# A change to a kernel

A Trainium2 kernel in raw Bass. Each change is traced through the code before it is run; then its result is given, and at the end why.

## The inputs

The reference program's inputs, by name, type and shape:

~~~text
x: float32 [32, 128, 128]
ctx_1024: float32 [32, 128, 128]
mask_BxSxS2_bf0: bool [32, 128, 128]
L0_attn_wq: float32 [1024, 128]
L0_attn_bq: float32 [1024]
L0_attn_wk: float32 [1024, 128]
L0_attn_bk: float32 [1024]
L0_attn_wv: float32 [1024, 128]
L0_attn_bv: float32 [1024]
L0_attn_wo: float32 [128, 1024]
L0_attn_bo: float32 [128]
L0_xattn_Wq: float32 [128, 128]
L0_xattn_bq: float32 [128]
L0_xattn_Wk: float32 [128, 128]
L0_xattn_bk: float32 [128]
L0_xattn_Wv: float32 [128, 128]
L0_xattn_bv: float32 [128]
L0_xattn_Wo: float32 [128, 128]
L0_xattn_bo: float32 [128]
L0_ffn_gamma: float32 [128]
L0_ffn_beta: float32 [128]
L0_ffn_Wr: float32 [128, 8]
L0_ffn_br: float32 [8]
L0_ffn_W1: float32 [8, 128, 512]
L0_ffn_b1: float32 [8, 512]
L0_ffn_W2: float32 [8, 512, 128]
L0_ffn_b2: float32 [8, 128]
L1_xattn_wq: float32 [128, 128]
L1_xattn_bq: float32 [128]
L1_xattn_wk: float32 [128, 128]
L1_xattn_bk: float32 [128]
L1_xattn_wv: float32 [128, 128]
L1_xattn_bv: float32 [128]
L1_xattn_wo: float32 [128, 128]
L1_xattn_bo: float32 [128]
L1_ffn_Wg: float32 [128, 16]
L1_ffn_bg: float32 [16]
L1_ffn_W1: float32 [16, 128, 512]
L1_ffn_b1: float32 [16, 512]
L1_ffn_W2: float32 [16, 512, 128]
L1_ffn_b2: float32 [16, 128]
~~~

## The kernel

This version passes the check below. Parts that the changes do not touch are left out, as marked.

~~~python
import concourse.bass as bass
from concourse import mybir
from contextlib import ExitStack
from dataclasses import dataclass
F32 = mybir.dt.float32
F16 = mybir.dt.float16
BF16 = mybir.dt.bfloat16
U32 = mybir.dt.uint32
I32 = mybir.dt.int32
U8 = mybir.dt.uint8
ALU = mybir.AluOpType
ACT = mybir.ActivationFunctionType
AX = mybir.AxisListType
P = 128
B = 32
S = 128
D = 128
H = 16
QUAD = 4
NQUAD = B // QUAD
UNITS = 4
HU = H // UNITS
LN_EPS = 1e-5
E0, E1 = 8, 16
F = 512
CAP1 = S * B // E1
WIDE = 256
TILES0 = 2 * S * B // WIDE + E0
RW = D + 2
SLOTS0 = E0 * S * B + (TILES0 - 2 * S * B // WIDE) * WIDE
SLOTS1 = E1 * CAP1
NSPLIT = 2
def hold(eng, s, value, held):
    eng.wait_ge(s, value)
    if not isinstance(value, int):
        eng.sem_inc(held, 1)
def release_semaphores(nc, sems):
    nc.clear_and_free_semaphores(sems)
    nc.all_engine_barrier()
@dataclass
class Mixture:
# ... lines 42 to 44 left out
    slots: object
    results: object
# ... lines 47 to 49 left out
    normed: bool
    early: int = 8
    ring: int = B
    rows: object = None
    w1h: object = None
    w1l: object = None
    w2h: object = None
    w2l: object = None
    b1p: object = None
    c2p: object = None
# ... lines 60 to 65 stand in the diff
def shared_mixture(nc, ctx, tag, w, k, slots, results, experts, top, tiles, normed):
    m = Mixture(tag=tag, w=w, k=k, slots=slots, results=results, E=experts, top=top, tiles=tiles, normed=normed)
    def sb(name, shape, dt=F32):
        return ctx.enter_context(nc.sbuf_tensor(f"{tag}_{name}", shape, dt))
    E = experts
    m.ring = 20 if normed else B
    m.rows = sb("rows", [P, top, m.ring, RW])
    m.w1h, m.w1l = sb("w1h", [P, m.early * F], F16), sb("w1l", [P, m.early * F], F16)
    m.w2h, m.w2l = sb("w2h", [P, m.early * F], F16), sb("w2l", [P, m.early * F], F16)
    m.b1p, m.c2p = sb("b1p", [P, E * F], F16), sb("c2p", [P, E * D], F16)
# ... lines 76 to 81 stand in the diff
    NU = B * UNITS
    ITEMS = ("ctxT", "k0", "k1", "k2", "k3", "xT", "q0", "q1", "q2", "q3", "v")
    NI = len(ITEMS)
    ITEM_SLOT = (-18, -17, -16, -14, -13, -11, -10, -8, -7, -5, -4)
    LOWS = NI - 1
    LA = 3
    NB = 4
    NXO = 4
    E, top, normed, planned, rows, RING = mix.E, mix.top, mix.normed, mix.planned, mix.rows, mix.ring
    mw, NSLOT = mix.w, mix.slots.shape[0]
    GROUPS = ((0, 8), (8, 8), (16, 4), (20, 4), (24, 4), (28, 4))
    NGRP, GMAX = len(GROUPS), 8
    TURN, LOGIT, RANK = (26, 29, 36) if normed else (23, 26, 33)
    APART = 4 // top
    REGION = S * B if planned else CAP1
# ... lines 97 to 100 left out
    NT, STEPS = mix.tiles, S * B // WIDE
    NF = F // P
    sems = []
    with ExitStack() as ctx:
        def sb(name, shape, dt=F32):
            return ctx.enter_context(nc.sbuf_tensor(f"{tag}_{name}", shape, dt))
        def many(name, count, shape, dt=F32):
            return [sb(f"{name}{i}", shape, dt) for i in range(count)]
        def sem(name):
            sems.append(nc.alloc_semaphore(f"{tag}_{name}"))
            return sems[-1]
        ident, identb = sb("ident", [P, P]), sb("identb", [P, P], BF16)
# ... lines 113 to 117 left out
        bias, low_rows, low_bias = sb("bias", [P, 2, UNITS]), sb("low_rows", [P, 2]), sb("low_bias", [P, 2, UNITS])
        vbias, vbias_b = sb("vbias", [P, 1]), sb("vbias_b", [P, P])
        obias, obias_v = sb("obias", [P, D]), sb("obias_v", [P, D])
        expo = sb("expo", [P, 2 * QUAD])
# ... lines 122 to 126 left out
        xh, xl, ch, cl = (sb(a, [P, QUAD * S], F16) for a in ("xh", "xl", "ch", "cl"))
        high = many("high", 2, [P, QUAD * S], F16)
        q = many("q", 2, [P, UNITS, QUAD * S], F16)
        krows = sb("krows", [P, UNITS, QUAD, S], F16)
        kblock = many("kblock", 2, [P, UNITS, QUAD, HU, S], F16)
# ... lines 132 to 134 left out
        turned = many("turned", 2, [P, UNITS * P])
# ... lines 136 to 138 left out
        NR = 2 if normed else 1
        mv = many("mv", 2, [P, QUAD, 2])
        rstd, nmr = many("rstd", 2, [P, NR, QUAD]), many("nmr", 2, [P, NR, QUAD])
        veps, nmean = sb("veps", [P, NR, QUAD]), sb("nmean", [P, 1, QUAD])
# ... lines 143 to 146 left out
        ids = sb("ids", [P, top, B], U32)
        rowsT = sb("rowsT", [P, QUAD * S])
# ... lines 149 to 159 left out
        send = sb("send", [P, B, top], U32)
# ... lines 161 to 163 left out
        if normed:
# ... lines 165 to 171 left out
        if planned:
            ebase, ebase_b = sb("ebase", [P, 1, E]), sb("ebase_b", [P, GMAX, E], BF16)
            steps, tile_no = sb("steps", [P, 1, STEPS]), sb("tile_no", [P, NT])
# ... lines 175 to 179 left out
        def ps(name):
            return ctx.enter_context(nc.psum_tensor(f"{tag}_{name}", [P, 512], F32))
# ... lines 182 to 185 left out
        s_ident, s_const, s_late = sem("const_ident"), sem("const_bias"), sem("const_late")
# ... lines 187 to 194 left out
        s_S, s_max, s_ST, s_exp = sem("scores_ps"), sem("max_done"), sem("scoresT_ps"), sem("exp_done")
# ... lines 196 to 198 left out
        s_oz, s_obh, s_obl, s_y, s_st, s_mv = (sem("obias_zero"), sem("obias_high"), sem("obias_low"), sem("y_sum"),
                                               sem("stats"), sem("variance"))
        s_half, s_rstd, s_ln = sem("rstd_half"), sem("rstd"), sem("ln_done")
        s_out = [sem(f"x_out{i}") for i in range(NXO)]
        s_rconst, s_rlate, s_k = sem("route_const"), sem("route_const_late"), sem("dve_step")
# ... lines 204 to 210 left out
        s_c, s_crow, s_c2h, s_c2l, s_c2p = (sem("const_ps"), sem("const_row"), sem("const_high"), sem("const_low"),
# ... lines 212 to 251 left out
        def wait(eng, s, value):
            if value > 0:
                eng.wait_ge(s, value)
# ... lines 255 to 268 left out
        def _(sp):
            def load(buf, sems_, frm, n):
                i = n % len(buf)
                sp.dma_start(buf[i][:], frm[QUAD * n:QUAD * n + QUAD].rearrange("b t d -> t b d")).then_inc(sems_[i], 16)
# ... lines 273 to 278 left out
            sp.dma_start(ident[:], k["ident"]).then_inc(s_ident, 16)
            load_weights("k")
            sp.dma_start(bias[:], w["bias"]).then_inc(s_const, 16)
            sp.dma_start(low_rows[:], k["low_rows"]).then_inc(s_const, 16)
# ... lines 283 to 286 left out
            for to, frm in ((identb[:], k["ident4"][:, 0:P]), (vbias[:], w["vbias"]), (expo[:], k["expo8"]),
                            (obias[:], w["obias"].partition_broadcast(P))):
                sp.dma_start(to, frm).then_inc(s_late, 16)
# ... lines 290 to 299 left out
            for t in range(FIRST, END):
# ... lines 301 to 318 left out
                if n is not None and n + 3 < NQUAD:
                    sp.wait_ge(s_y, 4 * n + 4)
                    load(xin, s_xin, src, n + 3)
                if t == -3:
                    for to, frm in rfirst:
                        sp.dma_start(to, frm).then_inc(s_rconst, 16)
                    for to, frm in rlate:
                        sp.dma_start(to, frm).then_inc(s_rlate, 16)
# ... lines 327 to 340 left out
            if normed:
                for i in range(NXO):
                    sp.wait_ge(s_out[i], 16 * (B // NXO))
# ... lines 344 to 350 left out
        def _(pe):
# ... lines 352 to 359 left out
            def emptied(i):
                if i < 0:
                    return
                _, what, n = work[i]
# ... lines 364 to 373 left out
            def item(i, what, n):
# ... lines 375 to 424 left out
                else:
                    a, c = what[0], slice(int(what[1]) * P, (int(what[1]) + 1) * P)
                    hi, lo = (ch, cl) if a == "k" else (xh, xl)
                    mm = three(out[:], wh[a][:, c], wl[a][:, c], hi[:], lo[:])
                mm.then_inc(s_item, 1)
            def scores(u):
# ... lines 431 to 443 left out
                nc.tensor.matmul(out[:], q[n % 2][:, g, b * S:(b + 1) * S],
                                 kblock[n % 2][:, g, b, :, :].rearrange("p j t -> p (j t)"),
                                 start=not masked, stop=True, skip_group_check=True).then_inc(s_S, 1)
# ... lines 447 to 471 left out
            def turn_back(row):
# ... lines 473 to 475 left out
                wait(pe, s_y, row)
# ... lines 477 to 479 left out
            def turn_att(row):
                pe.wait_ge(s_att, row + 1)
                nc.tensor.transpose(msc[:, 0:P], att[row % 2][:].rearrange("p h d -> p (h d)"), ident[:]).then_inc(s_aT, 1)
# ... lines 483 to 489 left out
            def constant_products():
# ... lines 491 to 501 left out
                mm.then_inc(s_c, 1)
# ... lines 503 to 527 left out
        def _(act):
# ... lines 529 to 531 left out
            def item(i, what, n):
# ... lines 533 to 547 left out
                else:
# ... lines 549 to 552 left out
                    nc.scalar.activation(high[m % 2][:], bank(i)[:], ACT.Identity, bias=low_bias[:, a, g:g + 1],
                                         scale=low_rows[:, a:a + 1]).then_inc(s_high, 1)
            def exp(u):
                act.wait_ge(s_ST, u + 1)
                wait(act, s_AV, u - 2)
                nc.scalar.activation(pt[u % 3][:], stp[u % 2][:], ACT.Exp, scale=scale).then_inc(s_exp, 1)
            def attended(row):
                act.wait_ge(s_AV, UNITS * (row + 1))
                wait(act, s_T4, row - 1)
                nc.scalar.copy(turned[row % 2][:], avp[:]).then_inc(s_ev, 1)
# ... lines 563 to 566 left out
            def norm(row):
                n, b = row // 4, row % 4
                act.wait_ge(s_rstd, n + 1)
                if normed:
                    wait(act, s_out[row % NXO], 16 * (row // NXO))
                    to = xout[row % NXO][:, 0, :]
                else:
                    to = rows[:, 0, row, 0:D]
                nc.scalar.activation(to, ysum[n % 2][:, b, :], ACT.Identity, scale=rstd[n % 2][:, 0, b:b + 1],
                                     bias=nmr[n % 2][:, 0, b:b + 1]).then_inc(s_ln, 1)
            def renorm(row):
# ... lines 578 to 580 left out
                nc.scalar.activation(xkeep[n % 2][:, b, :], ysum[n % 2][:, b, :], ACT.Identity,
                                     scale=rstd[n % 2][:, 1, b:b + 1], bias=nmr[n % 2][:, 1, b:b + 1]).then_inc(s_renorm, 1)
            def mask(n):
                act.wait_ge(s_min[n % 2], 16 * (n // 2 + 1))
                wait(act, s_S, 16 * (n - 1))
# ... lines 586 to 651 left out
        def _(pool):
# ... lines 653 to 673 left out
            def roots(n):
                i = n % 2
                pool.wait_ge(s_mv, 4 * n + 4)
# ... lines 677 to 683 left out
                nc.gpsimd.tensor_scalar(nmean[:, 0, :], mean, -1.0, None, ALU.mult).then_inc(s_half, 1)
# ... lines 685 to 688 left out
                nc.gpsimd.tensor_tensor(nmr[i][:], nmean[:].to_broadcast([P, NR, QUAD]), rstd[i][:], ALU.mult).then_inc(s_rstd, 1)
# ... lines 690 to 726 left out
        def _(dve):
            steps_done = [0]
            def link(ins):
                steps_done[0] += 1
                ins.then_inc(s_k, 1)
                dve.wait_ge(s_k, steps_done[0])
# ... lines 733 to 735 left out
            def item(i, what, n):
# ... lines 737 to 746 left out
                if what in ("ctxT", "xT"):
                    hi, lo = (ch, cl) if what == "ctxT" else (xh, xl)
                    nc.vector.tensor_tensor(lo[:], bank(i)[:], hi[:], ALU.subtract).then_inc(s_low, 1)
# ... lines 750 to 760 left out
            def peak(u):
                dve.wait_ge(s_S, u + 1)
# ... lines 763 to 765 left out
            def divide(row):
# ... lines 767 to 772 left out
                nc.vector.tensor_tensor(att[i][:], got[:, :, 0:DH], recip[i][:].unsqueeze(2).to_broadcast([P, H, DH]),
                                        ALU.mult).then_inc(s_att, 1)
# ... lines 775 to 777 left out
            def add(row):
# ... lines 779 to 784 left out
                nc.vector.tensor_tensor(ysum[n % 2][:, b, :], msc[:, P:2 * P], xin[n % 3][:, b, :], ALU.add).then_inc(s_y, 1)
                dve.wait_ge(s_y, row + 1)
                nc.vector.bn_stats(stats[row % 2][:], ysum[n % 2][:, b, :]).then_inc(s_st, 1)
                dve.wait_ge(s_st, row + 1)
                wait(dve, s_rstd, n - 1)
                nc.vector.bn_aggr(mv[n % 2][:, b, :], stats[row % 2][:]).then_inc(s_mv, 1)
# ... lines 791 to 841 left out
            def gates(g):
# ... lines 843 to 848 left out
                else:
                    link(nc.vector.reciprocal(gate(0), total[:, 0:size]))
                    nc.vector.tensor_tensor(gate(1), prob[:, 0:size, E], gate(0), ALU.mult).then_inc(s_gate, 1)
            def place_of(g):
# ... lines 853 to 865 left out
                else:
                    nc.vector.tensor_tensor(r, got_ranks, hot[0][:, 0:size, :], ALU.mult).then_inc(s_rank, 1)
# ... lines 868 to 877 left out
            def b1_low():
                dve.wait_ge(s_b1h, 2 if normed else 1)
# ... lines 880 to 898 left out
            def constant_rows():
                dve.wait_ge(s_c, 1)
# ... lines 901 to 911 left out
            dve.wait_ge(s_const, 16 * 2)
# ... lines 913 to 970 left out
    release_semaphores(nc, sems)
def own_attention_pass(nc, tag, src, dst, w, k, unused_slots, sums):
    HC = H // 2
    NU = B * UNITS
    PIECES = 2 * HC
    NF, NV = NQUAD * PIECES, NQUAD * 2 * QUAD
    AHEAD = 14
    NAT = 6
    NR = 3
    NQS = 3
    NXO = 4
    NST = 3
    sems = []
    with ExitStack() as ctx:
        def sb(name, shape, dt=F32):
            return ctx.enter_context(nc.sbuf_tensor(f"{tag}_{name}", shape, dt))
        def many(name, count, shape, dt=F32):
            return [sb(f"{name}{i}", shape, dt) for i in range(count)]
        def sem(name):
            sems.append(nc.alloc_semaphore(f"{tag}_{name}"))
            return sems[-1]
        ident, identb = sb("ident", [P, P]), sb("identb", [P, P], BF16)
# ... lines 993 to 999 left out
        bias = sb("bias", [P, 2, HC])
        vbias, vbias_b = sb("vbias", [P, HC]), sb("vbias_b", [P, HC, P])
        obias, obias4 = sb("obias", [P, D]), sb("obias4", [P, QUAD, D])
        expo = sb("expo", [P, 2])
# ... lines 1004 to 1014 left out
        ysum, stats, mv = many("ysum", 2, [P, D]), many("stats", 2, [P, 6]), many("mv", 2, [P, 2])
        veps, rstd = many("veps", 2, [P, 1]), many("rstd", 2, [P, 1])
# ... lines 1017 to 1020 left out
        def ps(name):
            return ctx.enter_context(nc.psum_tensor(f"{tag}_{name}", [P, 512], F32))
# ... lines 1023 to 1026 left out
        s_c = [sem(f"const{i}") for i in range(3)]
# ... lines 1028 to 1036 left out
        s_S, s_max, s_exp, s_rec, s_norm = (sem("scores_ps"), sem("max_done"), sem("exp_done"),
                                            sem("reciprocal"), sem("p_normed"))
        s_T, s_PT, s_AV, s_att, s_O = (sem("p_turned_ps"), sem("p_turned"), sem("attended_ps"),
                                       sem("attended"), sem("out_ps"))
        s_y, s_st, s_mv, s_rstd, s_ln = sem("y_sum"), sem("stats"), sem("variance"), sem("rstd"), sem("ln_done")
# ... lines 1042 to 1063 left out
        def wait(eng, s, value):
            if value > 0:
                eng.wait_ge(s, value)
# ... lines 1067 to 1070 left out
        def _(sp):
# ... lines 1072 to 1077 left out
            for to, frm in consts:
                sp.dma_start(to, frm).then_inc(s_c[0], 16)
            sp.dma_start(stage[1][:], w["k"]).then_inc(s_stage[1], 16)
            consts = [(tables[1][0][:], k["cosk"]), (tables[1][1][:], k["sink"]), (vbias[:], w["vbias"])]
            for to, frm in consts:
                sp.dma_start(to, frm).then_inc(s_c[1], 16)
# ... lines 1084 to 1087 left out
            for to, frm in consts:
                sp.dma_start(to, frm).then_inc(s_c[2], 16)
            load_x(1)
            for t in range(FIRST, LAST):
# ... lines 1092 to 1098 left out
                if 0 <= t < len(fills):
                    if t == 0:
                        sp.wait_ge(s_blank, 2)
                    to, frm = fills[t]
                    sp.dma_start(to, frm[:]).then_inc(s_fill, 16)
# ... lines 1104 to 1117 left out
            for i in range(NXO):
                sp.wait_ge(s_out[i], 16 * (B // NXO))
            sp.wait_ge(s_fill, 16 * len(fills))
        @block.tensor
        def _(pe):
# ... lines 1123 to 1126 left out
            def turn_x(n, t):
                pe.wait_ge(s_xin[n % 2], 16 * (n // 2 + 1))
                if n == 0:
                    pe.wait_ge(s_c[0], 16 * 4)
                wait(pe, s_xlo, n)
                wait(pe, s_y, outs_before(t))
# ... lines 1133 to 1136 left out
            def scores(u):
                n, b, g = unit(u)
                if u == 0:
                    pe.wait_ge(s_c[2], 16 * 4)
# ... lines 1141 to 1152 left out
                mm.then_inc(s_S, 1)
            def turn_p(u):
# ... lines 1155 to 1158 left out
                mm.then_inc(s_T, 1)
# ... lines 1160 to 1169 left out
            def values(i, t):
# ... lines 1171 to 1173 left out
                wait(pe, s_y, outs_before(t))
# ... lines 1175 to 1189 left out
            def out(row, t):
# ... lines 1191 to 1193 left out
                wait(pe, s_y, row)
# ... lines 1195 to 1224 left out
        def _(act):
# ... lines 1226 to 1233 left out
            def turned(u):
                act.wait_ge(s_T, u + 1)
                wait(act, s_AV, u - 1)
                nc.scalar.copy(pt[u % 2][:], ptp[u % 2][:]).then_inc(s_PT, 1)
            def exps(u):
# ... lines 1239 to 1241 left out
                for j in range(HU):
                    ins = nc.scalar.activation(p[i][:, j, :], scp[i][:, j * P:(j + 1) * P], ACT.Exp, scale=1.0,
                                               bias=negmax[i][:, j:j + 1], accum_out=total[i][:, j:j + 1])
                ins.then_inc(s_exp, 1)
            def qk_high(f):
                n, c, a = f // PIECES, f % PIECES // 2, f % 2
                act.wait_ge(s_qk, f + 1)
                wait(act, s_S, 16 * (n - 2) + (8 if c < 4 else 16))
# ... lines 1250 to 1284 left out
        def _(pool):
            def norm(u):
                i = u % 2
                pool.wait_ge(s_rec, u + 1)
                wait(pool, s_T, u - 1)
                nc.gpsimd.tensor_tensor(pn[i][:], p[i][:], recip[i][:].unsqueeze(2).to_broadcast([P, HU, P]), ALU.mult)\
                    .then_inc(s_norm, 1)
# ... lines 1292 to 1297 left out
            def residual(n):
# ... lines 1299 to 1301 left out
                wait(pool, s_y, 4 * (n - 1))
                nc.gpsimd.tensor_tensor(xres[n % 2][:], xin[n % 2][:], obias4[:], ALU.add).then_inc(s_res, 1)
            def root(row):
                pool.wait_ge(s_mv, row + 1)
# ... lines 1306 to 1308 left out
                nc.gpsimd.tensor_scalar(veps[i][:], mv[i][:, 1:2], LN_EPS, None, ALU.add).then_inc(s_rstd, 1)
                pool.wait_ge(s_rstd, 2 * row + 1)
                nc.gpsimd.tensor_tensor(rstd[i][:], veps[i][:], expo[:, 0:1], ALU.pow).then_inc(s_rstd, 1)
            nc.gpsimd.memset(unused[:], 1.0).then_inc(s_blank, 1)
            nc.gpsimd.memset(zeros[:], 0.0).then_inc(s_blank, 1)
            pool.wait_ge(s_c[2], 16 * 4)
# ... lines 1315 to 1325 left out
        def _(dve):
# ... lines 1327 to 1337 left out
            def peak(u):
                i = u % 2
                dve.wait_ge(s_S, u + 1)
# ... lines 1341 to 1343 left out
            def rotate(f):
# ... lines 1345 to 1348 left out
                nc.vector.scalar_tensor_tensor(out=crossed[i][:], in0=prj[f % 2][:], scalar=bias[:, a, c:c + 1],
                                               in1=tables[a][1][:], op0=ALU.add, op1=ALU.mult).then_inc(s_sin, 1)
                nc.vector.scalar_tensor_tensor(out=straight[i][:], in0=prj[f % 2][:], scalar=bias[:, a, c:c + 1],
                                               in1=tables[a][0][:], op0=ALU.add, op1=ALU.mult).then_inc(s_rot, 1)
# ... lines 1353 to 1357 left out
            def add(row):
# ... lines 1359 to 1361 left out
                nc.vector.tensor_tensor(ysum[row % 2][:], msc[:, 0:D], xres[row // 4 % 2][:, row % 4, :], ALU.add).then_inc(s_y, 1)
                dve.wait_ge(s_y, row + 1)
                nc.vector.bn_stats(stats[row % 2][:], ysum[row % 2][:]).then_inc(s_st, 1)
                dve.wait_ge(s_st, row + 1)
                nc.vector.bn_aggr(mv[row % 2][:], stats[row % 2][:]).then_inc(s_mv, 1)
            def norm(row):
                dve.wait_ge(s_rstd, 2 * row + 2)
                wait(dve, s_out[row % NXO], 16 * (row // NXO))
                nc.vector.tensor_scalar(xout[row % NXO][:, 0, :], ysum[row % 2][:], mv[row % 2][:, 0:1], rstd[row % 2][:], ALU.subtract, ALU.mult)\
                    .then_inc(s_ln, 1)
            split(0)
            low(0)
            dve.wait_ge(s_c[0], 16 * 4)
            dve.wait_ge(s_c[1], 16 * 3)
# ... lines 1376 to 1379 left out
            for t in range(FIRST + 1, LAST + 4):
# ... lines 1381 to 1393 left out
                if t == -AHEAD + 1:
                    dve.wait_ge(s_c[2], 16 * 4)
# ... lines 1396 to 1398 left out
                if done is not None:
                    norm(done)
                if row is not None:
                    add(row)
    release_semaphores(nc, sems)
def expert_pass(nc, mix, src, dst):
    tag, w, k, slots, results = mix.tag, mix.w, mix.k, mix.slots, mix.results
    E, NF, NT, W, top, normed, planned = mix.E, F // P, mix.tiles, WIDE, mix.top, mix.normed, mix.planned
    NW = W // P
    NSLOT = slots.shape[0]
    NRES = top * S * B
    FIRST_LATE, NS = 2 * mix.early, 2 * E
    NX = 8
    NY = 4
    NST = 6
    NGOT = 3
    sems = []
    with ExitStack() as ctx:
        def sb(name, shape, dt=F32):
            return ctx.enter_context(nc.sbuf_tensor(f"{tag}x_{name}", shape, dt))
        def sem(name):
            sems.append(nc.alloc_semaphore(f"{tag}x_{name}"))
            return sems[-1]
        def many(name, count, shape, dt=F32):
            return [sb(f"{name}{i}", shape, dt) for i in range(count)]
        def ps(name):
            return ctx.enter_context(nc.psum_tensor(f"{tag}x_{name}", [P, 512], F32))
        def wait(eng, s, value):
            if value > 0:
                eng.wait_ge(s, value)
        ident, expo4 = sb("ident", [P, P]), sb("expo4", [P, QUAD])
# ... lines 1430 to 1438 left out
        yo = many("yo", NY, [P, NW, D])
        if not normed:
            got, out = many("got", NGOT, [P, top, QUAD, D]), many("out", 2, [P, QUAD, D])
            stats, mv = many("stats", 2, [P, QUAD, 6]), many("mv", 2, [P, QUAD, 2])
            veps, rstd, nmean, nmr = (many(a, 2, [P, QUAD]) for a in ("veps", "rstd", "nmean", "nmr"))
# ... lines 1444 to 1447 left out
        s_const, s_expo, s_fill = sem("const"), sem("expo"), sem("filled")
# ... lines 1449 to 1451 left out
        s_H, s_hh, s_hl, s_Y, s_y = sem("hidden_ps"), sem("hidden_high"), sem("hidden_low"), sem("out_ps"), sem("out_sb")
        s_o = [sem(f"results_out{i}") for i in range(NY)]
        s_pos = sem("by_position")
        s_got = [sem(f"fetched{i}") for i in range(NGOT)]
        s_add, s_mv2, s_r2, s_out, s_st = (sem("sum_step"), sem("sum_variance"), sem("sum_rstd"), sem("sum_normed"),
                                           [sem(f"stored{i}") for i in range(2)])
        block = ctx.enter_context(nc.Block())
        def late_piece(n):
            e, second = divmod(n, 2)
            c, to = slice(e * F, (e + 1) * F), slice((e - mix.early) * F, (e - mix.early + 1) * F)
            return (w["w2"][:, c], w2h[:, to], w2l[:, to]) if second else (w["w1"][:, c], w1h[:, to], w1l[:, to])
# ... lines 1463 to 1467 left out
        def _(sp):
# ... lines 1469 to 1475 left out
            def load(j):
                if j >= NX:
                    sp.wait_ge(s_o[(j - NX) % NY], 16 * NW * ((j - NX) // NY + 1))
                sp.dma_start(xg[j % NX][:], rows_of(j).rearrange("(a p) d -> p a d", p=P)).then_inc(s_in[j % NX], 16)
            def load_weights(n):
                i = n - FIRST_LATE
                wait(sp, s_wl, i - NST + 1)
                sp.dma_start(stage[i % NST][:], late_piece(n)[0]).then_inc(s_stage[i % NST], 16)
            sp.dma_start(ident[:], k["ident"]).then_inc(s_const, 16)
# ... lines 1485 to 1490 stand in the diff
                for n in range(FIRST_LATE + NST + 2 * (j - NX), min(FIRST_LATE + NST + 2 * (j - NX) + 2, NS)):
                    load_weights(n)
                load(j)
            if normed:
                for a in range(4):
                    sp.dma_start(mix.by_position[32 * a:32 * a + 32].rearrange("b n t d -> b n (t d)"),
                                 src.rearrange("b (n a t) d -> a b n (t d)", a=4, t=4)[a]).then_inc(s_pos, 16)
                sp.wait_ge(s_pos, 64)
# ... lines 1499 to 1504 stand in the diff
                for t in range(top):
                    r = t * S * B + 4 * n * S
                    sp.dma_start(got[n % NGOT][:, t, :, :], results[r:r + 4 * S, :].rearrange("(b s) d -> s b d", s=S))\
                      .then_inc(s_got[n % NGOT], 16)
            def store(n):
                sp.wait_ge(s_out, n + 1)
                sp.dma_start(dst[4 * n:4 * n + 4].rearrange("b t d -> t b d"), out[n % 2][:]).then_inc(s_st[n % 2], 16)
            for n in range(NGOT):
# ... lines 1513 to 1517 left out
            for i in range(2):
                sp.wait_ge(s_st[i], 16 * NQUAD // 2)
        @block.tensor
        def _(pe):
            def turn(j):
                pe.wait_ge(s_in[j % NX], 16 * (j // NX) + 16)
                wait(pe, s_xl, j)
                for a in range(NW):
                    mm = nc.tensor.transpose(pT[:, a * P:(a + 1) * P], xg[j % NX][:, a, 0:D], ident[:])
                mm.then_inc(s_turn, 1)
            def up(j, e):
# ... lines 1529 to 1533 left out
                w1h, w1l, _, _, at_e = weights_of(e)
# ... lines 1535 to 1543 left out
            def down(j, e):
                i = j % 2
                pe.wait_ge(s_hl, j + 1)
                wait(pe, s_y, j - 1)
                if not planned:
                    wait(pe, s_wl, 2 * j + 2 - FIRST_LATE)
                _, _, w2h, w2l, at_e = weights_of(e)
# ... lines 1551 to 1559 left out
                mm.then_inc(s_Y, 1)
# ... lines 1561 to 1567 left out
            pe.wait_ge(s_const, 16)
# ... lines 1569 to 1572 left out
            for j in range(NT):
                if j + 2 < NT:
                    turn(j + 2)
                if j + 1 < NT:
                    up(j + 1, e[j + 1])
                down(j, e[j])
                if j + 2 < NT:
                    e.append(expert_of(j + 2))
        @block.scalar
        def _(act):
# ... lines 1583 to 1590 left out
            def hidden(j):
                i = j % 2
                act.wait_ge(s_H, j + 1)
                wait(act, s_Y, j - 1)
                for t in range(NH):
                    ins = nc.scalar.activation(hh[i][:, t * 512:(t + 1) * 512], pH[i][t][:], ACT.Relu)
                ins.then_inc(s_hh, 1)
            tile(0)
            tile(1)
            hidden(0)
            for j in range(NT):
                if j + 2 < NT:
                    tile(j + 2)
                if j + 1 < NT:
# ... lines 1605 to 1610 stand in the diff
                if n >= 2:
                    act.wait_ge(s_st[i], 16 * (n // 2))
                for b in range(QUAD):
                    ins = nc.scalar.activation(out[i][:, b, :], got[n % NGOT][:, 0, b, :], ACT.Identity, scale=rstd[i][:, b:b + 1],
                                               bias=nmr[i][:, b:b + 1])
                ins.then_inc(s_out, 1)
            for n in range(0 if normed else NQUAD):
                finish(n)
        @block.gpsimd
        def _(pool):
            nc.gpsimd.memset(ones_w[:], 1.0).then_inc(s_fill, 1)
            def root(n):
# ... lines 1623 to 1626 left out
                nc.gpsimd.tensor_scalar(veps[i][:], mv[i][:, :, 1], LN_EPS, None, ALU.add).then_inc(s_r2, 1)
                nc.gpsimd.tensor_scalar(nmean[i][:], mv[i][:, :, 0], -1.0, None, ALU.mult).then_inc(s_r2, 1)
                pool.wait_ge(s_r2, 4 * n + 2)
                nc.gpsimd.tensor_tensor(rstd[i][:], veps[i][:], expo4[:], ALU.pow).then_inc(s_r2, 1)
                pool.wait_ge(s_r2, 4 * n + 3)
                nc.gpsimd.tensor_tensor(nmr[i][:], nmean[i][:], rstd[i][:], ALU.mult).then_inc(s_r2, 1)
            for j in range(NT):
                pool.wait_ge(s_y, j + 1)
                for a in range(NW):
                    pool.indirect_dma_start(results, bass.IndirectOffsetOnAxis(ap=xg[j % NX][:, a, D:D + 1].bitcast(U32), axis=0),
                                            yo[j % NY][:, a, :], None, bounds_check=NRES - 1,
                                            oob_is_err=False).then_inc(s_o[j % NY], 16)
            pool.wait_ge(s_expo, 16)
            for n in range(0 if normed else NQUAD):
                root(n)
        @block.vector
        def _(dve):
# ... lines 1644 to 1658 left out
            def result(j):
                dve.wait_ge(s_Y, j + 1)
                wait(dve, s_o[j % NY], 32 * (j // NY))
                for a in range(NW):
                    ins = nc.vector.tensor_scalar(yo[j % NY][:, a, :], pY[j % 2][:, a * D:(a + 1) * D],
                                                  xg[j % NX][:, a, D + 1:D + 2], None, ALU.mult)
                ins.then_inc(s_y, 1)
# ... lines 1666 to 1668 left out
            for j in range(NT):
                if j + 2 < NT:
                    tile(j + 2)
                if j + 1 < NT:
# ... lines 1673 to 1681 left out
            def combine(n):
# ... lines 1683 to 1686 left out
                then(nc.vector.scalar_tensor_tensor(out=y[:, 0, :, :], in0=before, scalar=1.0,
                                                    in1=y[:, 0, :, :], op0=ALU.mult, op1=ALU.add))
                for b in range(QUAD):
                    ins = nc.vector.bn_stats(stats[i][:, b, :], y[:, 0, b, :])
                then(ins)
                if n >= 2:
                    dve.wait_ge(s_r2, 4 * (n - 2) + 4)
                for b in range(QUAD):
                    ins = nc.vector.bn_aggr(mv[i][:, b, :], stats[i][:, b, :])
                ins.then_inc(s_mv2, 1)
# ... lines 1697 to 1703 stand in the diff
    sems = []
    with ExitStack() as ctx:
        def sb(name, shape, dt):
            return ctx.enter_context(nc.sbuf_tensor(f"{tag}_{name}", shape, dt))
        def sem(name):
            sems.append(nc.alloc_semaphore(f"{tag}_{name}"))
# ... lines 1710 to 1742 stand in the diff
        def skewed(stages):
            for n in range(NG + max(lag for lag, _ in stages)):
                for lag, f in stages:
                    if max(-lag, 0) <= n - lag < NG:
# ... lines 1747 to 1758 stand in the diff
            sp.wait_ge(s_st, 64 * NG)
        @block.tensor
        def _(pe):
            pe.wait_ge(s_c, 64)
            tile = lambda t: slice(t * P, (t + 1) * P)
            def turn(n, i):
                pe.wait_ge(s_x, n + 1)
                late(pe, s_Ts, n, 2)
                for t in range(TG):
                    mm = nc.tensor.transpose(xTp[i][:, tile(t)], x[:, n, t, :], ident[:])
                mm.then_inc(s_T, 1)
            def score(n, i):
                pe.wait_ge(s_Ts, n + 1)
                late(pe, s_e, n, 2)
                nc.tensor.matmul(sc[i][:], identb[:], blocks[:], start=True, stop=False, skip_group_check=True)
                for t in range(TG):
                    mm = nc.tensor.matmul(sc[i][:, tile(t)], xT[i][:, tile(t)], xT[i][:, tile(t)], start=False,
                                          stop=True, skip_group_check=True)
                mm.then_inc(s_S, 1)
            def turn_p(n, i):
                pe.wait_ge(s_e, n + 1)
                late(pe, s_Ps, n, 2)
                for t in range(TG):
                    mm = nc.tensor.transpose(pTp[i][:, tile(t)], p[i][:, tile(t)], ident[:])
                mm.then_inc(s_P, 1)
            def attend(n, i):
                pe.wait_ge(s_Ps, n + 1)
                late(pe, s_y, n, 2)
                for t in range(TG):
                    mm = nc.tensor.matmul(yp[i][:, tile(t)], pT[i][:, tile(t)], x[:, n, t, :], start=True, stop=True)
                mm.then_inc(s_Y, 1)
# ... lines 1790 to 1796 stand in the diff
                    ins = nc.scalar.activation(x[:, n, t, :], first[i][:, t, :], ACT.Identity, scale=rstd0[i][:, t:t + 1],
                                               bias=nmr0[i][:, t:t + 1])
                ins.then_inc(s_x, 1)
            def turned(n, i):
                act.wait_ge(s_T, n + 1)
                late(act, s_S, n, 2)
                nc.scalar.copy(xT[i][:], xTp[i][:]).then_inc(s_Ts, 1)
            def exp(n, i):
                act.wait_ge(s_b, n + 1)
                late(act, s_P, n, 2)
                late(act, s_y, n, 2)
                for t in range(TG):
                    c = slice(t * P, (t + 1) * P)
                    ins = nc.scalar.activation(p[i][:, c], sc[i][:, c], ACT.Exp, scale=scale, bias=bias[i][:, t:t + 1],
                                               accum_out=total[i][:, t:t + 1])
                ins.then_inc(s_e, 1)
            def p_turned(n, i):
# ... lines 1814 to 1820 stand in the diff
                for t in range(2):
                    pool.wait_ge(s_part[t][chunk_of(n)], 64)
                late(pool, s_mv0, n, 2)
                nc.gpsimd.tensor_tensor(pair[i][:], part[0][:, n], part[1][:, n], ALU.add).then_inc(s_pair, 1)
            def first_roots(n, i):
                pool.wait_ge(s_mv0, n + 1)
                late(pool, s_x, n, 2)
                nc.gpsimd.tensor_scalar(veps0[i][:], mv0[i][:, :, 1], LN_EPS, None, ALU.add)
                nc.gpsimd.tensor_scalar(nmean0[i][:], mv0[i][:, :, 0], -1.0, None, ALU.mult).then_inc(s_half0, 1)
                pool.wait_ge(s_half0, 2 * n + 1)
                nc.gpsimd.tensor_tensor(rstd0[i][:], veps0[i][:], expo[:], ALU.pow).then_inc(s_half0, 1)
                pool.wait_ge(s_half0, 2 * n + 2)
                nc.gpsimd.tensor_tensor(nmr0[i][:], nmean0[i][:], rstd0[i][:], ALU.mult).then_inc(s_r0, 1)
# ... lines 1834 to 1842 stand in the diff
        @block.vector
        def _(dve):
            steps = [0]
            def link(ins):
                steps[0] += 1
                ins.then_inc(s_k, 1)
                dve.wait_ge(s_k, steps[0])
            def add_first(n, i):
                dve.wait_ge(s_pair, n + 1)
                late(dve, s_x, n, 2)
                link(nc.vector.scalar_tensor_tensor(out=first[i][:], in0=x[:, n], scalar=2.0, in1=pair[i][:],
                                                    op0=ALU.mult, op1=ALU.add))
                for t in range(TG):
                    ins = nc.vector.bn_stats(stats0[i][:, t, :], first[i][:, t, :])
                link(ins)
                late(dve, s_r0, n, 2)
                for t in range(TG):
                    ins = nc.vector.bn_aggr(mv0[i][:, t, :], stats0[i][:, t, :])
                ins.then_inc(s_mv0, 1)
            def peak(n, i):
                dve.wait_ge(s_S, n + 1)
                late(dve, s_e, n, 2)
                link(nc.vector.tensor_reduce(top[i][:], sc[i][:].rearrange("p (t c) -> p t c", t=TG), AX.X, ALU.max))
                nc.vector.tensor_scalar(bias[i][:], top[i][:], -scale, None, ALU.mult).then_inc(s_b, 1)
# ... lines 1867 to 1872 stand in the diff
                                                         scalar=recip[i][:, t:t + 1], in1=x[:, n, t, :],
                                                         op0=ALU.mult, op1=ALU.add)
                ins.then_inc(s_y, 1)
                dve.wait_ge(s_y, n + 1)
                for t in range(TG):
                    ins = nc.vector.bn_stats(stats[i][:, t, :], y[i][:, t, :])
                link(ins)
                for t in range(TG):
# ... lines 1881 to 1888 stand in the diff
            skewed([(5, norm), (4, add), (2, peak), (0, add_first)])
    release_semaphores(nc, sems)
def decoder_kernel(nc, out, **a):
    k = {n[2:]: v for n, v in a.items() if n.startswith("c_")}
    def group(tag):
        return {n[len(tag):]: v for n, v in a.items() if n.startswith(tag)}
    def rows(name, shape=(B, S, D)):
        return nc.dram_tensor(name, shape, F32, kind="Internal").ap()
    x1, x2, x4 = (rows(f"after{i}") for i in (1, 2, 4))
    slots0, results0 = rows("slots0", (SLOTS0, RW)), rows("results0", (2 * S * B, D))
    slots1, results1 = rows("slots1", (SLOTS1, RW)), rows("results1", (S * B, D))
    cross = float(8) ** -0.5
    own_attention_pass(nc, "own", a["x"], x1, group("own_"), k, (slots0, slots1), results1)
    with ExitStack() as shared:
# ... lines 1903 to 1910 stand in the diff
        expert_pass(nc, mix, None, out)
def constants():
    import numpy as np
    bf = mybir.dt.np(BF16)
    c = {"ident": np.eye(P, dtype=np.float32), "ident4": np.tile(np.eye(P, dtype=bf), (1, QUAD))}
    c["causal4"] = np.tile(np.triu(np.full((P, P), -1e30, np.float32), 1), (1, QUAD)).astype(bf)
    dh = 64
    theta = np.float32(10000.0) ** (np.arange(0, dh, 2, dtype=np.float32) / np.float32(dh))
    freqs = np.arange(S, dtype=np.float32)[:, None] * (np.float32(1.0) / theta)[None, :]
# ... lines 1920 to 1922 left out
    for name, scale in (("q", np.float32(dh ** -0.5)), ("k", np.float32(1))):
        c[f"cos{name}"] = np.ascontiguousarray(np.tile(np.cos(emb).T.astype(np.float32) * scale, (2, QUAD)))
        c[f"sin{name}"] = np.ascontiguousarray(np.tile((np.sin(emb) * sign).T.astype(np.float32)[partner] * scale, (2, QUAD)))
    own = np.zeros((P, 2, HU, P), np.float32)
    cross = np.zeros((P, UNITS, HU, P), np.float32)
    for u in range(UNITS):
        for part in range(NSPLIT):
            for j in range(HU):
                own[32 * u + HU * part + j, u % 2, j, :] = 1
                cross[32 * u + HU * part + j, u, j, :] = 1
# ... lines 1933 to 1938 left out
    c["expo"] = np.full((P, 2), -0.5, np.float32)
    c["expo8"] = np.full((P, 2 * QUAD), -0.5, np.float32)
    c["expo4"] = np.full((P, QUAD), -0.5, np.float32)
# ... lines 1942 to 1945 left out
    c["region"] = np.tile(np.arange(16, dtype=np.float32) * (S * B), (P, 1))
    for n in (4, 8):
        c[f"keep{n}"] = np.tile((np.arange(16 * n) % n != 0).astype(np.float32), (P, 1))
    c["ids"] = (np.arange(2 * B, dtype=np.uint32)[None, :] * S + np.arange(P, dtype=np.uint32)[:, None]).astype(np.uint32)
    c["tile_at"] = np.tile(np.arange(TILES0, dtype=np.float32) * WIDE, (P, 1))
    c["steps"] = np.tile(np.arange(S * B // WIDE, dtype=np.float32) * WIDE, (P, 1))
    c["tile_no"] = np.tile(np.arange(TILES0, dtype=np.float32), (P, 1))
    at = np.arange(P) // B
    c["blocks"] = np.tile(np.where(at[:, None] == at[None, :], np.float32(0), np.float32(-1e30)).astype(bf), (1, 4))
    return c
def rows_own(t):
    import numpy as np
    out = np.zeros((P, 8) + t.shape[1:], t.dtype)
# ... lines 1959 to 1962 left out
def rows_cross(t):
    import numpy as np
    out = np.zeros((P, 4) + t.shape[1:], t.dtype)
# ... lines 1966 to 1970 left out
def attention_layout(own, wq, bq, wk, bk, wv, bv, wo, bo):
# ... lines 1972 to 1974 left out
    no = wo.shape[1] // P
# ... lines 1976 to 1978 left out
    r["bias"] = np.ascontiguousarray(np.stack([rows(bq), rows(bk)], axis=1))
    return r
def mixture_layout(w1, b1, w2, b2):
    import numpy as np
    e = w1.shape[0]
# ... lines 1984 to 1987 left out
def lay_out(inputs):
# ... lines 1989 to 1991 left out
    get = lambda tag, names: [f[f"{tag}_{n}"] for n in names]
# ... lines 1993 to 2001 left out
    arrays = {"x": f["x"], "ctx": f["ctx_1024"], "mask": f["mask_BxSxS2_bf0"]}
# ... lines 2003 to 2018 left out
~~~

## The check

Each version is built for the chip and then run in the instruction-level simulator with its race detector on. The run must end, and the outputs must be finite and agree with the reference within bounds. A version can fail by a data race, a semaphore race, a deadlock, NaN or inf, wrong values, a read of memory that it has not written, or a refusal by the build. The simulator fills memory that was never written with NaN and refuses most reads of bytes that still belong to an earlier tile.

## Change 1, to the kernel above

~~~diff
--- before.py
+++ after.py
@@ -60,6 +60,7 @@
     tile_expert: object = None
     tile_row: object = None
     by_position: object = None
+    closing: object = None
     @property
     def planned(self):
         return self.top == 2
@@ -76,6 +77,32 @@
     if m.planned:
         m.tile_expert, m.tile_row = sb("tile_expert", [P, tiles], I32), sb("tile_row", [P, tiles], I32)
     return m
+@dataclass
+class Closing:
+    ident: object
+    identb: object
+    blocks: object
+    expo: object
+    part: list
+    s_const: object
+    s_part: list
+    CHUNKS = ((0, 1), (1, 2), (2, 4), (4, 6), (6, 8))
+    def load_constants(self, eng, k):
+        for to, frm in ((self.expo, k["expo4"]), (self.ident, k["ident"]), (self.identb, k["ident4"][:, 0:P]),
+                        (self.blocks, k["blocks"])):
+            eng.dma_start(to[:], frm).then_inc(self.s_const, 16)
+    def load_parts(self, eng, t, results):
+        by_row = results.rearrange("(t b n a q) d -> t a b n (q d)", t=2, b=B, a=4, q=4)
+        for c, (lo, hi) in enumerate(self.CHUNKS):
+            for a in range(4):
+                eng.dma_start(self.part[t][32 * a:32 * a + 32, lo:hi].rearrange("b n q d -> b n (q d)"), by_row[t, a, :, lo:hi])\
+                   .then_inc(self.s_part[t][c], 16)
+def closing_inputs(nc, ctx, tag):
+    def sb(name, shape, dt=F32):
+        return ctx.enter_context(nc.sbuf_tensor(f"{tag}_{name}", shape, dt))
+    return Closing(sb("ident", [P, P]), sb("identb", [P, P], BF16), sb("blocks", [P, 4 * P], BF16), sb("expo", [P, 4]),
+                   [sb(f"part{t}", [P, S // 16, 4, D]) for t in range(2)], nc.alloc_semaphore(f"{tag}_const"),
+                   [[nc.alloc_semaphore(f"{tag}_part{t}{c}") for c in range(len(Closing.CHUNKS))] for t in range(2)])
 def cross_attention_pass(nc, tag, src, ctx_src, mask_src, dst, w, k, scale, mix):
     masked = mask_src is not None
     DH, W = 8, 32
@@ -1485,6 +1512,8 @@
             for j in range(NX):
                 load(j)
             sp.dma_start(expo4[:], k["expo4"]).then_inc(s_expo, 16)
+            if normed:
+                mix.closing.load_constants(sp, k)
             for n in range(FIRST_LATE, min(FIRST_LATE + NST, NS)):
                 load_weights(n)
             for j in range(NX, NT):
@@ -1499,6 +1528,7 @@
             for i in range(NY):
                 sp.wait_ge(s_o[i], 32 * (NT // NY))
             if normed:
+                mix.closing.load_parts(sp, 0, results)
                 return
             def fetch(n):
                 wait(sp, s_out, n - 2)
@@ -1605,6 +1635,10 @@
                     hidden(j + 1)
                 for n in range(FIRST_LATE + 2 * j, min(FIRST_LATE + 2 * j + 2, NS)):
                     high(n)
+            if normed:
+                for i in range(NY):
+                    act.wait_ge(s_o[i], 32 * (NT // NY))
+                mix.closing.load_parts(act, 1, results)
             def finish(n):
                 i = n % 2
                 act.wait_ge(s_r2, 4 * n + 4)
@@ -1697,7 +1731,7 @@
             for n in range(0 if normed else NQUAD):
                 combine(n)
     release_semaphores(nc, sems)
-def position_attention_pass(nc, tag, x, results, dst, k):
+def position_attention_pass(nc, tag, x, closing, dst):
     scale = float(D) ** -0.5
     TG = 4
     NG = S // (4 * TG)
@@ -1710,33 +1744,26 @@
             return sems[-1]
         def two(name, shape, dt=F32):
             return [sb(f"{name}{i}", shape, dt) for i in range(2)]
-        ident, identb, blocks = sb("ident", [P, P], F32), sb("identb", [P, P], BF16), sb("blocks", [P, TG * P], BF16)
-        expo = sb("expo", [P, TG], F32)
+        ident, identb, blocks, expo, part = closing.ident, closing.identb, closing.blocks, closing.expo, closing.part
         out = sb("out", [P, NG, TG, D], F32)
-        part = [sb(f"part{t}", [P, NG, TG, D], F32) for t in range(2)]
         pair, first, stats0, mv0 = two("pair", [P, TG, D]), two("first", [P, TG, D]), two("stats0", [P, TG, 6]), two("mv0", [P, TG, 2])
         veps0, rstd0, nmean0, nmr0 = (two(n, [P, TG]) for n in ("veps0", "rstd0", "nmean0", "nmr0"))
         xT, p, pT = two("xT", [P, TG * P]), two("p", [P, TG * P]), two("pt", [P, TG * P])
         top, bias, total, recip = (two(n, [P, TG]) for n in ("top", "bias", "total", "recip"))
         y, stats, mv = two("y", [P, TG, D]), two("stats", [P, TG, 6]), two("mv", [P, TG, 2])
-        veps, rstd = two("veps", [P, TG]), two("rstd", [P, TG])
+        veps, rstd, nmean, nmr = (two(n, [P, TG]) for n in ("veps", "rstd", "nmean", "nmr"))
         xTp, sc, pTp, yp = [[ctx.enter_context(nc.psum_tensor(f"{tag}_{n}{i}", [P, 512], F32)) for i in range(2)]
                             for n in ("xTp", "sc", "pTp", "yp")]
-        s_c, s_T, s_Ts, s_S, s_b, s_e, s_P, s_Ps, s_Y, s_y, s_mv, s_r, s_o, s_st, s_k = (
-            sem(n) for n in ("const", "turned", "turned_sb", "scores", "bias", "exp", "p_turned", "p_turned_sb",
+        s_T, s_Ts, s_S, s_b, s_e, s_P, s_Ps, s_Y, s_y, s_mv, s_r, s_o, s_st, s_k = (
+            sem(n) for n in ("turned", "turned_sb", "scores", "bias", "exp", "p_turned", "p_turned_sb",
                              "out_ps", "summed", "variance", "rstd", "normed", "stored", "step"))
         s_pair, s_mv0, s_half0, s_r0, s_x = sem("pair"), sem("variance0"), sem("rstd0_half"), sem("rstd0"), sem("x_normed")
-        CHUNKS = ((0, 1), (1, 2), (2, 4), (4, 6), (6, 8))
-        s_part = [[sem(f"part{t}{c}") for c in range(len(CHUNKS))] for t in range(2)]
+        s_oa = sem("normed_by_scalar")
+        s_c, s_part = closing.s_const, closing.s_part
+        sems += [s_c] + s_part[0] + s_part[1]
         block = ctx.enter_context(nc.Block())
         def chunk_of(n):
-            return next(c for c, (lo, hi) in enumerate(CHUNKS) if lo <= n < hi)
-        def load_parts(eng, t):
-            by_row = results.rearrange("(t b n a q) d -> t a b n (q d)", t=2, b=B, a=4, q=TG)
-            for c, (lo, hi) in enumerate(CHUNKS):
-                for a in range(4):
-                    eng.dma_start(part[t][32 * a:32 * a + 32, lo:hi].rearrange("b n q d -> b n (q d)"), by_row[t, a, :, lo:hi])\
-                       .then_inc(s_part[t][c], 16)
+            return next(c for c, (lo, hi) in enumerate(closing.CHUNKS) if lo <= n < hi)
         def late(eng, s, n, back):
             if n >= back:
                 eng.wait_ge(s, n - back + 1)
@@ -1747,12 +1774,9 @@
                         f(n - lag, (n - lag) % 2)
         @block.sync
         def _(sp):
-            for to, frm in ((expo[:], k["expo4"]), (ident[:], k["ident"]), (identb[:], k["ident4"][:, 0:P]),
-                            (blocks[:], k["blocks"])):
-                sp.dma_start(to, frm).then_inc(s_c, 16)
-            load_parts(sp, 0)
             for n in range(NG):
                 sp.wait_ge(s_o, n + 1)
+                sp.wait_ge(s_oa, n + 1)
                 for a in range(4):
                     sp.dma_start(dst[:, 4 * (4 * n + a):4 * (4 * n + a) + TG, :], out[32 * a:32 * a + 32, n])\
                       .then_inc(s_st, 16)
@@ -1790,7 +1814,6 @@
             skewed([(3, attend), (2, turn_p), (1, score), (0, turn)])
         @block.scalar
         def _(act):
-            load_parts(act, 1)
             def normed(n, i):
                 act.wait_ge(s_r0, n + 1)
                 for t in range(TG):
@@ -1814,7 +1837,13 @@
                 act.wait_ge(s_P, n + 1)
                 late(act, s_Y, n, 2)
                 nc.scalar.copy(pT[i][:], pTp[i][:]).then_inc(s_Ps, 1)
-            skewed([(3, p_turned), (2, exp), (1, turned), (0, normed)])
+            def norm(n, i):
+                act.wait_ge(s_r, 3 * n + 3)
+                for t in range(TG // 2, TG):
+                    ins = nc.scalar.activation(out[:, n, t, :], y[i][:, t, :], ACT.Identity, scale=rstd[i][:, t:t + 1],
+                                               bias=nmr[i][:, t:t + 1])
+                ins.then_inc(s_oa, 1)
+            skewed([(5, norm), (3, p_turned), (2, exp), (1, turned), (0, normed)])
         @block.gpsimd
         def _(pool):
             def add_parts(n, i):
@@ -1834,9 +1863,13 @@
             def roots(n, i):
                 pool.wait_ge(s_mv, n + 1)
                 late(pool, s_o, n, 2)
-                nc.gpsimd.tensor_scalar(veps[i][:], mv[i][:, :, 1], LN_EPS, None, ALU.add).then_inc(s_r, 1)
-                pool.wait_ge(s_r, 2 * n + 1)
+                late(pool, s_oa, n, 2)
+                nc.gpsimd.tensor_scalar(veps[i][:], mv[i][:, :, 1], LN_EPS, None, ALU.add)
+                nc.gpsimd.tensor_scalar(nmean[i][:], mv[i][:, :, 0], -1.0, None, ALU.mult).then_inc(s_r, 1)
+                pool.wait_ge(s_r, 3 * n + 1)
                 nc.gpsimd.tensor_tensor(rstd[i][:], veps[i][:], expo[:], ALU.pow).then_inc(s_r, 1)
+                pool.wait_ge(s_r, 3 * n + 2)
+                nc.gpsimd.tensor_tensor(nmr[i][:], nmean[i][:], rstd[i][:], ALU.mult).then_inc(s_r, 1)
             add_parts(0, 0)
             pool.wait_ge(s_c, 64)
             skewed([(4, roots), (0, first_roots), (-1, add_parts)])
@@ -1867,6 +1900,7 @@
             def add(n, i):
                 dve.wait_ge(s_Y, n + 1)
                 late(dve, s_o, n, 2)
+                late(dve, s_oa, n, 2)
                 link(nc.vector.reciprocal(recip[i][:], total[i][:]))
                 for t in range(TG):
                     ins = nc.vector.scalar_tensor_tensor(out=y[i][:, t, :], in0=yp[i][:, t * D:(t + 1) * D],
@@ -1881,8 +1915,8 @@
                     ins = nc.vector.bn_aggr(mv[i][:, t, :], stats[i][:, t, :])
                 ins.then_inc(s_mv, 1)
             def norm(n, i):
-                dve.wait_ge(s_r, 2 * n + 2)
-                for t in range(TG):
+                dve.wait_ge(s_r, 3 * n + 2)
+                for t in range(TG // 2):
                     ins = nc.vector.tensor_scalar(out[:, n, t, :], y[i][:, t, :], mv[i][:, t, 0:1],
                                                   rstd[i][:, t:t + 1], ALU.subtract, ALU.mult)
                 ins.then_inc(s_o, 1)
@@ -1903,8 +1937,9 @@
         mix = shared_mixture(nc, shared, "mix0", group("mix0_"), k, slots0, results0, E0, 2, TILES0, True)
         cross_attention_pass(nc, "cross0", x1, a["ctx"], a["mask"], x2, group("cross0_"), k, cross, mix)
         mix.by_position = shared.enter_context(nc.sbuf_tensor("mix0_by_position", [P, S // 16, 4, D], F32))
+        mix.closing = closing_inputs(nc, shared, "closing")
         expert_pass(nc, mix, x2, None)
-        position_attention_pass(nc, "position", mix.by_position, results0, x4, k)
+        position_attention_pass(nc, "position", mix.by_position, mix.closing, x4)
     with ExitStack() as shared:
         mix = shared_mixture(nc, shared, "mix1", group("mix1_"), k, slots1, results1, E1, 1, E1, False)
         cross_attention_pass(nc, "cross1", x4, a["ctx"], None, None, group("cross1_"), k, cross, mix)
~~~

### Trace

1. Hunks in order.
   - `Mixture` gains a `closing` field.
   - A new `Closing` dataclass holds ident, identb, blocks, expo, two parts, `s_const` and `s_part`. `closing_inputs` allocates seven... counted in step 2.
   - `expert_pass` on sync issues `load_constants` after `expo4`, and `load_parts(sp, 0, results)` after the `s_o` waits.
   - `expert_pass` on scalar waits on `s_o`, then issues `load_parts(act, 1, results)`.
   - `position_attention_pass` takes `closing`, drops its own constants, parts and loads, adds `nmean`, `nmr` and `s_oa`, and appends the closing semaphores to `sems`.
   - Its sync loop waits on `s_oa` as well as `s_o`.
   - Scalar gets `norm` for t = 2, 3 at lag 5; the vector `norm` keeps t = 0, 1.
   - Pool `roots` makes three increments of `s_r` instead of two, and vector `add` waits on `s_oa`.
   - The call sites change.

2. Construction. The step 1 count is corrected: `closing_inputs` allocates six tensors (ident, identb, blocks, expo, two parts) and 1 + 2·5 = 11 semaphores. The positional order ident, identb, blocks, expo, part list, const, part semaphores matches the field order. `CHUNKS` has no annotation, so it is a class attribute and not a constructor field. `part` is [P, S // 16, 4, D] = [P, 8, 4, 128], as the old [P, NG, TG, D] with NG = 128/16 = 8. `blocks` [P, 512] equals [P, TG * P]. The call passes `mix.by_position, mix.closing, x4` to `x, closing, dst`. The printed body uses neither `k` nor `results` any more.

3. Space during the mix0 expert pass. The new persistent tensors take 32768 + 512 + 256 + 1024 + 16 = 34576 B per partition. The other shared ones are rows 2·20·130·4 = 20800, weights 4·8192 = 32768, b1p 8192, c2p 2048, tile tables 320 and by_position 16384. Together that is 115088 B. The Trainium skill gives about 208 KiB usable, leaving over 95 KB. The visible expert buffers (eight xg of 1040 B, four yo of 1024 B) are small. The remaining shapes are left out, so the total cannot be formed; what can be seen is far from the limit. The position pass only moves its constants and parts and adds four [P, 4] tensors.

4. Who owns the closing bytes before they are loaded? They are allocated after `cross_attention_pass` returns, whose tail is `release_semaphores` with `all_engine_barrier()`. `expert_pass` allocates while they are live, and its stack exits leave them live, because they belong to `shared`. The position pass allocates beside them. A DMA that is still landing in `part` when the expert block ends therefore targets bytes no other tensor can hold.

5. Do the part loads read `results0` too early? Each tile j issues two indirect DMAs, each `.then_inc(s_o[j % NY], 16)`. With NT = TILES0 = 32 + 8 = 40 and NY = 4, each semaphore gets 10·2·16 = 320. Sync waits `32 * (NT // NY)` = 320 on all four, and scalar now waits the same 320 itself. 320 is the full total, so no other set of increments can meet it. The Trainium skill says only the full count means the data has landed. Scalar does not lean on sync's wait, and this closes the DRAM read.

6. Does anything clear a closing semaphore in flight? The expert pass hands only its own `sems` to the release; the closing ones come from `nc.alloc_semaphore` and are not in that list. How the helper clears a list is not printed, and nothing printed makes it touch semaphores outside its argument. The position pass then waits `s_c` at 64 on tensor and pool: four loads of 16. Pool waits each `s_part[t][chunk_of(n)]` at 64, four loads a = 0..3. For n = 0..7 the chunks are 0, 1, 2, 2, 3, 3, 4, 4, so all ten reach their full count before `sems += [s_c] + s_part[0] + s_part[1]` is released. The list is flat.

7. Constant users. Tensor reads ident, identb and blocks after `pe.wait_ge(s_c, 64)`. Pool reads expo in `first_roots` and `roots` after `pool.wait_ge(s_c, 64)`. `add_parts(0, 0)` before that wait needs only parts. Vector and scalar read none of the constants. The source `k["expo4"]` is [P, 4], the destination's shape.

8. `s_r` arithmetic. For n = 0 the increments are nmean → 1, rstd → 2, nmr → 3; pool waits 1 then 2, vector waits 2, scalar waits 3. For n = 3: nmean → 10, rstd → 11, nmr → 12, with waits 10, 11, 11, 12. For n = 7: 22, 23, 24. Could nmean(n+1) raise the count before nmr(n)? Both are pool instructions; the skill's GpSimdE queue is strict FIFO and each core finishes its share of one before the next, and an instruction completes only when all eight cores have. So 3n+3 means nmr(n) completed.

9. `veps` now has no increment. The pow waits `s_r` at 3n+1, raised by the later nmean instruction. Every core does its share of veps before its share of nmean, and nmean's completion needs all eight cores. The pow's veps bytes are therefore written, each by the core that reads them. The operands are all SBUF, legal for pool.

10. Reuse of two-deep buffers, tried at n = 2.
    - `roots(2)` rewrites veps[0], nmean[0], rstd[0] and nmr[0]. It waits `s_o` ≥ 1 (vector norm 0 read rstd[0]) and `s_oa` ≥ 1 (scalar norm 0 read rstd[0] and nmr[0]). Scalar norm 0 waited for `s_r` 3, so pool's own reads are over too.
    - `add(2)` rewrites y[0], and later stats[0] and mv[0]. It waits `s_o` ≥ 1 and the added `late(dve, s_oa, n, 2)` ≥ 1, covering scalar's read of y[0]. Pool's two reads of mv[0] precede `s_r` 1, hence `s_oa` 1.
    - At n = 7 both waits ask for 6, given by norm(5).

11. Output. Vector writes `out[:, n, 0:2]` and scalar writes `out[:, n, 2:4]`, disjoint, each n once. The store waits n + 1 on both. For n = 7 that is 8 and 8, the totals. `s_st` still sees 64 per n.

12. Can scalar's lag-5 norm close a cycle? At scalar step s, norm(s−5) comes first and needs roots(s−5) from pool step s−1. That needs add(s−5) at vector step s−1, which needs attend(s−5), the first call of tensor step s−2, which needs p_turned(s−5) at scalar step s−2.
    - Side waits: roots(s−5) and add(s−5) need `s_oa` from norm(s−7), scalar step s−2.
    - Pool step s−2 ends with first_roots(s−2) and add_parts(s−1). The first needs vector step s−2 and x(s−4) from scalar step s−4.
    - Vector step s−2's peak(s−4) needs score at tensor step s−3, fed by scalar step s−3.
    - Every path lands on scalar step s−2 or earlier. For s = 5 norm(0) needs p_turned(0) at step 3. At the tail, s = 12, norm(7) needs p_turned(7) at step 10. No cycle.

13. Values. Scalar computes y·rstd + (−mean·rstd), the same as vector's (y − mean)·rstd. The per-partition slices `t:t + 1` of rstd and nmr match t. `TG // 2, TG` gives 2 and 3, and vector covers 0 and 1.

14. The mix1 path. `normed` is False, so neither `mix.closing` call runs and the None default is never touched.

15. Weighing. The riskiest new access is scalar's load of `results0` inside the expert pass, closed by `act.wait_ge(s_o[i], 32 * (NT // NY))`. Next is scalar's read of y[i], closed by `late(dve, s_oa, n, 2)` in `add`. The residue is how DMAs in flight pass the block's end and the semaphore release, which the printed lines do not show failing. The forecast is a pass.

Verdict before the run: it passes the check (chance of passing: 86 in 100).

### Result

The version passed the check. It also gave the right result on a Trainium2 chip.

## Why change 1 passed

A near version failed with a semaphore race:

~~~text
SemaphoreRace: DVE (I-25804) increments semaphore 122:position_normed from 2 to 3 and is not ordered after SP (I-25111)'s wait for it >= 2, which can be met by Activation (I-25406) (incremented it to 2) and also by this update: on hardware the wait may pass after either.
~~~

From that version to this one:

~~~diff
--- before.py
+++ after.py
@@ -1759,4 +1759,5 @@
                              "out_ps", "summed", "variance", "rstd", "normed", "stored", "step"))
         s_pair, s_mv0, s_half0, s_r0, s_x = sem("pair"), sem("variance0"), sem("rstd0_half"), sem("rstd0"), sem("x_normed")
+        s_oa = sem("normed_by_scalar")
         s_c, s_part = closing.s_const, closing.s_part
         sems += [s_c] + s_part[0] + s_part[1]
@@ -1775,5 +1776,6 @@
         def _(sp):
             for n in range(NG):
-                sp.wait_ge(s_o, 2 * n + 2)
+                sp.wait_ge(s_o, n + 1)
+                sp.wait_ge(s_oa, n + 1)
                 for a in range(4):
                     sp.dma_start(dst[:, 4 * (4 * n + a):4 * (4 * n + a) + TG, :], out[32 * a:32 * a + 32, n])\
@@ -1841,5 +1843,5 @@
                     ins = nc.scalar.activation(out[:, n, t, :], y[i][:, t, :], ACT.Identity, scale=rstd[i][:, t:t + 1],
                                                bias=nmr[i][:, t:t + 1])
-                ins.then_inc(s_o, 1)
+                ins.then_inc(s_oa, 1)
             skewed([(5, norm), (3, p_turned), (2, exp), (1, turned), (0, normed)])
         @block.gpsimd
@@ -1861,6 +1863,6 @@
             def roots(n, i):
                 pool.wait_ge(s_mv, n + 1)
-                if n >= 2:
-                    pool.wait_ge(s_o, 2 * n - 2)
+                late(pool, s_o, n, 2)
+                late(pool, s_oa, n, 2)
                 nc.gpsimd.tensor_scalar(veps[i][:], mv[i][:, :, 1], LN_EPS, None, ALU.add)
                 nc.gpsimd.tensor_scalar(nmean[i][:], mv[i][:, :, 0], -1.0, None, ALU.mult).then_inc(s_r, 1)
@@ -1898,6 +1900,6 @@
             def add(n, i):
                 dve.wait_ge(s_Y, n + 1)
-                if n >= 2:
-                    dve.wait_ge(s_o, 2 * n - 2)
+                late(dve, s_o, n, 2)
+                late(dve, s_oa, n, 2)
                 link(nc.vector.reciprocal(recip[i][:], total[i][:]))
                 for t in range(TG):
~~~

The weak place is the pair of writers of one `out` slot. Vector `norm` writes t = 0, 1 and scalar `norm` writes t = 2, 3, and sync stores the whole of `out[32 * a:32 * a + 32, n]`. In this version each counter has one writer: `ins.then_inc(s_o, 1)` on vector and `ins.then_inc(s_oa, 1)` on scalar. The store waits `n + 1` on both, so each half is known to be written. `late(..., s_o, n, 2)` and `late(..., s_oa, n, 2)` in `roots` and `add` protect `y`, `mv`, `rstd` and `nmr` in the same way.

The near version put both engines on `s_o`, and sync waited `2 * n + 2`. For n = 0 that is 2. The message says Activation raised the count to 2, while DVE's increment from 2 to 3 is unordered after the wait and could also meet it. By the code, vector `norm(1)` does not wait for scalar `norm(0)`, so two vector increments could reach 2 and the store could take unwritten t = 2, 3. The waits `2 * n - 2` in `roots` and `add` are not named by the message. The rule comes from the message: a sum of two unordered engines that more than one set of increments can meet does not say whose work is done.

The trace in hindsight. The forecast was right. Steps 10 and 11 decided it: they follow separate waits on `s_o` and `s_oa` for reuse and for the store, though no step asks what one shared counter would do. Step 1's "allocates seven" is false: the true count is six, as step 2 corrects. Step 14's "neither `mix.closing` call" miscounts: there are three such calls (`load_constants` and two of `load_parts`), all under `if normed`, so its conclusion stands. The other figures recount: 34576 B, 115088 B, 320, and the `s_r` values up to 24. Step 3's remaining buffers rest on left-out shapes, and step 6 on how `nc.clear_and_free_semaphores` clears its list, which is not printed; the simulator and chip passes settle the fit and show no failure there. Step 12 leaves out `late(act, s_y, n, 2)` in `exp`: at scalar step s it needs add(s−4), which leads back to scalar step s−1, so the conclusion stands.

To carry over. When part of one engine's work moves to a second engine, check that every wait for the joint result can be met by only one set of increments and that this set proves both engines' work, for instance by counting each engine on its own semaphore or by waiting for the full total. Check the buffer-reuse waits as well as the final store.
